# A change to a kernel

A Trainium2 kernel in raw Bass. Each change is traced through the code before it is run; then its result is given, and at the end why.

## The inputs

From the reference program:

~~~python
kernel_name = 'mk_gnn_preln_d4_gnn_r64_3c44a3'
~~~

The reference program's inputs, by name, type and shape:

~~~text
x: float32 [100000, 64]
src: int32 [50000]
dst: int32 [50000]
edge_type_8: int32 [50000]
L0_gnn_W: float32 [64, 64]
L0_gnn_b: float32 [64]
L1_gnn_edge_matrix: float32 [8, 4096]
L1_gnn_w_ih: float32 [192, 64]
L1_gnn_w_hh: float32 [192, 64]
L1_gnn_b_ih: float32 [192]
L1_gnn_b_hh: float32 [192]
L2_gnn_Wq: float32 [64, 256]
L2_gnn_Wk: float32 [64, 256]
L2_gnn_Wv: float32 [64, 256]
L2_gnn_Wo: float32 [256, 64]
L2_gnn_gamma: float32 [64]
L2_gnn_beta: float32 [64]
L3_gnn_W1: float32 [64, 64]
L3_gnn_W2: float32 [64, 64]
~~~

## The kernel

This version passes the check below. Parts that the changes do not touch are left out, as marked.

~~~python
from contextlib import ExitStack
import concourse.bass as bass
from concourse import mybir
F32 = mybir.dt.float32
BF16 = mybir.dt.bfloat16
FP16 = mybir.dt.float16
I32 = mybir.dt.int32
U32 = mybir.dt.uint32
ALU = mybir.AluOpType
ACT = mybir.ActivationFunctionType
AX = mybir.AxisListType
P = 128
# ... lines 13 to 15 left out
DEPTH = 3
# ... lines 17 to 23 left out
        self.sem, self.base = handle, 0
def given(value):
    return not isinstance(value, int) or value > 0
def at(i, q, delta=0):
    return (q + delta) % DEPTH, DEPTH * i + (q + delta), i + (q + delta) // DEPTH + 1
# ... lines 29 to 37 left out
def graph_layers(nc, x, src, dst, edge_type, w0t, b0, at_w, w_iht, w_hht, b_ih, b_hh,
# ... lines 39 to 41 left out
    BATCHES = -(-N // BATCH)
# ... lines 43 to 53 left out
    def dram(name, shape):
        return nc.dram_tensor(name, shape, F32, kind="Internal").ap()
# ... lines 56 to 67 left out
    with whole_kernel:
# ... lines 69 to 133 left out
        ln = [[signal(f"ln{k}_{s}") for s in ("sum", "centred", "squared", "var", "std", "rstd")]
              for k in range(2)]
        h_new = signal("h_new")
# ... lines 137 to 369 left out
        def node_streams(sp, loads, stores, freed, done, behind=2):
            def load(i, q):
# ... lines 372 to 374 left out
                for table, tile in loads:
                    if isinstance(b, int) and b == BATCHES - 1 and table.shape[0] == N:
# ... lines 377 to 379 left out
            def store(i, q):
                slot, b, _ = at(i, q)
                sp.wait_ge(done.sem, done.base + 2 * b + 2)
                for table, tile in stores:
                    if isinstance(b, int) and b == BATCHES - 1 and table.shape[0] == N:
# ... lines 385 to 387 left out
            def body(i, q):
                load(i + (q + 1) // DEPTH, (q + 1) % DEPTH)
                if not isinstance(i, int) or DEPTH * i + q >= behind:
                    store(i + (q - behind) // DEPTH, (q - behind) % DEPTH)
# ... lines 392 to 399 left out
                body(R - 1, q)
            for q in range(DEPTH - behind, DEPTH):
                store(R - 1, q)
            store(R, 0)
            for slot in range(DEPTH):
                sp.wait_ge(stored[slot].sem, stored[slot].base + 16 * len(stores) * (R + (slot == 0)))
        def stored_before(engine, i, q, n_stores):
            slot, _, uses = at(i, q, -DEPTH)
            if given(uses * 16 * n_stores):
                engine.wait_ge(stored[slot].sem, stored[slot].base + uses * 16 * n_stores)
        def node_signals(n_loads, n_stores):
            R = BATCHES // DEPTH
            return ([(loaded[s], 16 * n_loads * (R + (s == 0))) for s in range(DEPTH)]
                    + [(stored[s], 16 * n_stores * (R + (s == 0))) for s in range(DEPTH)])
        LN_SUM, LN_CENTRED, LN_SQUARED, LN_VAR, LN_STD, LN_RSTD = range(6)
        class Norm:
            def __init__(self, k, ctx, pre):
                self.s = ln[k]
                self.sum = sb(f"{pre}_sum", [P, 2, HALF], F32, ctx)
                self.xc = sb(f"{pre}_xc", [P, 2, HALF, F], F32, ctx)
                self.sq = sb(f"{pre}_sq", [P, 2, HALF, F], F32, ctx)
                self.var = sb(f"{pre}_var", [P, 2, HALF], F32, ctx)
                self.std = sb(f"{pre}_std", [P, 2, HALF], F32, ctx)
                self.rstd = sb(f"{pre}_rstd", [P, 2, HALF], F32, ctx)
            def dve_sum(self, dve, n, s, xs):
                dve.tensor_reduce(self.sum[:, s, :], xs, AX.X, ALU.add).then_inc(self.s[LN_SUM].sem, 1)
            def dve_centre(self, dve, n, s, xs):
                dve.wait_ge(self.s[LN_SUM].sem, self.s[LN_SUM].base + n + 1)
                dve.scalar_tensor_tensor(out=self.xc[:, s, :, :], in0=self.sum[:, s, :].unsqueeze(2).to_broadcast([P, HALF, F]),
                                         scalar=-1.0 / F, in1=xs, op0=ALU.mult, op1=ALU.add).then_inc(self.s[LN_CENTRED].sem, 1)
            def act_square(self, act, n, s):
                act.wait_ge(self.s[LN_CENTRED].sem, self.s[LN_CENTRED].base + n + 1)
                if given(n - 1):
                    act.wait_ge(self.s[LN_VAR].sem, self.s[LN_VAR].base + n - 1)
                act.activation(self.sq[:, s, :, :], self.xc[:, s, :, :], ACT.Square, scale=float(F) ** -0.5).then_inc(self.s[LN_SQUARED].sem, 1)
            def dve_var(self, dve, n, s):
                dve.wait_ge(self.s[LN_SQUARED].sem, self.s[LN_SQUARED].base + n + 1)
                dve.tensor_reduce(self.var[:, s, :], self.sq[:, s, :, :], AX.X, ALU.add).then_inc(self.s[LN_VAR].sem, 1)
            def act_std(self, act, n, s):
                act.wait_ge(self.s[LN_VAR].sem, self.s[LN_VAR].base + n + 1)
                if given(n - 1):
                    act.wait_ge(self.s[LN_RSTD].sem, self.s[LN_RSTD].base + n - 1)
                act.activation(self.std[:, s, :], self.var[:, s, :], ACT.Sqrt, bias=eps_t[:, 0:1]).then_inc(self.s[LN_STD].sem, 1)
            def dve_rstd(self, dve, n, s):
                dve.wait_ge(self.s[LN_STD].sem, self.s[LN_STD].base + n + 1)
                dve.reciprocal(self.rstd[:, s, :], self.std[:, s, :]).then_inc(self.s[LN_RSTD].sem, 1)
            def dve_relu(self, dve, n, s, outs, scale=None, ready=None):
                ready = ready or self.s[LN_RSTD]
                dve.wait_ge(ready.sem, ready.base + n + 1)
                scale = self.rstd[:, s, :] if scale is None else scale
                return dve.scalar_tensor_tensor(out=outs, in0=self.xc[:, s, :, :], scalar=0.0,
                                                in1=scale.unsqueeze(2).to_broadcast([P, HALF, F]), op0=ALU.max, op1=ALU.mult)
            def totals(self):
                return [(s, 2 * BATCHES) for s in self.s]
        def gate(engine):
            engine.sem_inc(turn.sem, 1)
        def cols(i, q, s):
            _, b, _ = at(i, q)
            return bass.ds(b * SLOTS + s * HALF, HALF)
        def spread(a):
            return a.unsqueeze(2).to_broadcast([P, HALF, F])
        with ExitStack() as ctx:
            x_in = sb("p0_x", [P, DEPTH, SLOTS * F], F32, ctx)
            h_t = sb("p0_h", [P, DEPTH, SLOTS * F], F32, ctx)
            t_out = sb("p0_t", [P, DEPTH, SLOTS * F], F32, ctx)
            hT = sb("p0_hT", [P, 2, 512], F32, ctx)
            turn_ps = [ps(f"p0_turn{k}", [P, 512], ctx) for k in range(2)]
            lin_ps = [ps(f"p0_lin{k}", [P, 512], ctx) for k in range(2)]
            norm = Norm(0, ctx, "p0")
            block = ctx.enter_context(nc.Block())
            def half(tile, slot, s):
                return halves(tile[:, slot, s * HALF * F:(s + 1) * HALF * F])
            @block.sync
            def _(sp):
                node_streams(sp, [(x, x_in)], [(t0, t_out), (acc0, t_out)], ln[0][LN_CENTRED], t_done)
            @block.vector
            def _(dve):
                def finish(i, q):
                    slot, b, _ = at(i, q)
                    stored_before(dve, i, q, 2)
# ... lines 480 to 492 stand in the diff
                        finish(i + (q - 1) // DEPTH, (q - 1) % DEPTH)
                    for s in range(2):
                        norm.dve_rstd(dve, 2 * b + s, s)
                    if given(2 * (b - DEPTH) + 2):
# ... lines 497 to 502 stand in the diff
            def _(act):
                def body(i, q):
                    _, b, _ = at(i, q)
                    for s in range(2):
                        norm.act_square(act, 2 * b + s, s)
                    for s in range(2):
                        norm.act_std(act, 2 * b + s, s)
                    for s in range(2):
                        act.wait_ge(node_turned.sem, node_turned.base + 2 * b + s + 1)
                        if given(2 * b + s - 1):
                            act.wait_ge(node_out.sem, node_out.base + 2 * b + s - 1)
                        act.activation(hT[:, s, :], turn_ps[s][:, :], ACT.Copy).then_inc(node_copied.sem, 1)
                rounds(act, body, BATCHES)
            @block.tensor
            def _(pe):
                def body(i, q):
                    slot, b, _ = at(i, q)
                    for s in range(2):
                        pe.wait_ge(h_new.sem, h_new.base + 2 * b + s + 1)
                        if given(2 * b + s - 1):
                            pe.wait_ge(node_copied.sem, node_copied.base + 2 * b + s - 1)
                        for k in range(4):
                            at_k = (s * HALF + 2 * k) * F
                            last = pe.transpose(turn_ps[s][:, k * P:(k + 1) * P], h_t[:, slot, at_k:at_k + P], ident[:, :])
                        last.then_inc(node_turned.sem, 1)
                    for s in range(2):
                        pe.wait_ge(node_copied.sem, node_copied.base + 2 * b + s + 1)
                        if given(2 * b + s - 1):
                            pe.wait_ge(t_done.sem, t_done.base + 2 * b + s - 1)
                        pe.matmul(lin_ps[s][:, :], ones3[:, :], b0_parts[:, :], start=True, stop=False, skip_group_check=True)
                        for k in range(4):
                            last = pe.matmul(lin_ps[s][:, k * P:(k + 1) * P], hT[:, s, k * P:(k + 1) * P], w0_pair[:, :],
                                             start=False, stop=k == 3, skip_group_check=True)
                        last.then_inc(node_out.sem, 1)
                rounds(pe, body, BATCHES)
            advance(node_signals(1, 2) + norm.totals()
                    + [(s, 2 * BATCHES) for s in (t_done, h_new, node_turned, node_copied, node_out)])
# ... lines 540 to 546 stand in the diff
                types = sb(f"{pre}_types", [P, DEPTH, TILES], BF16, ctx) if kind == "types" else None
                into_st = sb(f"{pre}_into", [P, DEPTH, TILES], I32, ctx)
                got = [sb(f"{pre}_got{k}", [P, DEPTH, TILES, F], F32, ctx) for k in range(NG)]
                match = sb(f"{pre}_match", [P, DEPTH, TILES, GROUP], BF16, ctx)
                sums = sb(f"{pre}_sums", [P, DEPTH, TILES * F], F32, ctx)
                diag = sb(f"{pre}_diag", [P, TILES, P], BF16, ctx)
                count_ps = ps(f"{pre}_count", [P, TILES], ctx) if find_into else None
                gap = sb(f"{pre}_gap", [P, TILES], F32, ctx)
                move = sb(f"{pre}_move", [P, TILES], F32, ctx)
                rows_ps = ps(f"{pre}_rows", [P, GROUP], ctx)
                sum_ps = ps(f"{pre}_sum", [P, TILES * F], ctx)
                parts = sb(f"{pre}_parts", [P, DEPTH, 3, TILES * F], BF16, ctx)
                rest = sb(f"{pre}_rest", [P, TILES * F], F32, ctx)
                if kind == "types":
                    type_ps = ps(f"{pre}_type", [P, GROUP], ctx)
                    turn_ps = ps(f"{pre}_turn", [F, GROUP], ctx)
                    msgT_ps = ps(f"{pre}_msgTps", [F, GROUP], ctx)
                    msgT = sb(f"{pre}_msgT", [F, GROUP], F32, ctx)
                    msg = ps(f"{pre}_msgps", [P, TILES * F], ctx)
                    hT = sb(f"{pre}_hT", [P, DEPTH, GROUP], F32, ctx)
                    split = sb(f"{pre}_split", [P, DEPTH, TYPES // 2, GROUP], F32, ctx)
                if kind == "attention":
                    turn_ps = ps(f"{pre}_turn", [F, GROUP], ctx)
                    proj_ps = ps(f"{pre}_proj", [P, TILES, 2 * HEADS * F], ctx)
                    hT = sb(f"{pre}_hT", [F, DEPTH, GROUP], F32, ctx)
                    msg = sb(f"{pre}_msg", [P, TILES * F], F32, ctx)
                    prod = sb(f"{pre}_prod", [P, TILES, HEADS, F], F32, ctx)
                    score = sb(f"{pre}_score", [P, TILES, HEADS], F32, ctx)
                    top = sb(f"{pre}_top", [P, TILES], F32, ctx)
                    below = sb(f"{pre}_below", [P, TILES, HEADS], F32, ctx)
                    ex = sb(f"{pre}_ex", [P, TILES, HEADS], F32, ctx)
                    exs = sb(f"{pre}_exs", [P, TILES], F32, ctx)
                    rex = sb(f"{pre}_rex", [P, TILES], F32, ctx)
                    attn = sb(f"{pre}_attn", [P, TILES, HEADS], F32, ctx)
                freed = {None: [rest_left], "types": [turned], "attention": [turned, att[0]]}[kind]
                block = ctx.enter_context(nc.Block())
                def group_cols(g):
                    return bass.ds(g * TILES, TILES)
                def whole(slot):
                    if kind is None:
                        return got[0][:, slot, :, :].rearrange("p t f -> p (t f)")
                    return msg[:, :]
                def there(i, q, delta):
                    g = at(i, q, delta)[1]
                    return not isinstance(g, int) or g < GROUPS
                @block.scalar
                def _(act):
                    def stage_group(i, q, delta):
                        slot, g, uses = at(i, q, delta)
                        if given((uses - 1) * 16 * TILES * NG):
                            act.wait_ge(gathered[slot].sem, gathered[slot].base + (uses - 1) * 16 * TILES * NG)
                        if given(g - DEPTH + 1):
                            act.wait_ge(matched.sem, matched.base + g - DEPTH + 1)
                        if find_into:
                            if given(g - DEPTH + 1):
                                act.wait_ge(into_known.sem, into_known.base + g - DEPTH + 1)
                        gate(act)
                        for k, (_, rows, scale, offset) in enumerate(gathers):
                            act.activation(stage[:, slot, k, :], rows[:, group_cols(g)], ACT.Copy, scale=scale, bias=offset)
                        if kind == "types":
                            act.activation(types[:, slot, :], type_f[:, group_cols(g)], ACT.Copy)
                        act.activation(keys[:, slot, :], key[:, group_cols(g)], ACT.Copy).then_inc(rows_staged.sem, 1)
                    def copy_turned(i, q, delta):
                        slot, g, _ = at(i, q, delta)
                        act.wait_ge(turned.sem, turned.base + g + 1)
                        used = {"types": by_type, "attention": projected}[kind]
                        if given(g - DEPTH + 1):
                            act.wait_ge(used.sem, used.base + g - DEPTH + 1)
                        if kind == "types":
                            act.activation(hT[F:P, slot, :], turn_ps[:, :], ACT.Copy)
                        act.activation(hT[0:F, slot, :], turn_ps[:, :], ACT.Copy).then_inc(turned_copied.sem, 1)
                    def copy_messages(i, q, delta):
                        _, g, _ = at(i, q, delta)
                        act.wait_ge(messages_turned.sem, messages_turned.base + g + 1)
                        if given(g):
                            act.wait_ge(messages.sem, messages.base + g)
                        act.activation(msgT[:, :], msgT_ps[:, :], ACT.Copy).then_inc(messages_copied.sem, 1)
                    def first_two_parts(i, q, delta):
                        slot, g, uses = at(i, q, delta)
                        if kind is None:
                            act.wait_ge(gathered[slot].sem, gathered[slot].base + uses * 16 * TILES * NG)
# ... lines 628 to 635 left out
                    def body(i, q):
                        slot, g, uses = at(i, q)
                        if there(i, q, AHEAD + 1):
                            stage_group(i, q, AHEAD + 1)
                        if kind == "types":
                            first_two_parts(i, q, 0)
                        if kind == "attention":
                            act.wait_ge(att[2].sem, att[2].base + g + 1)
                            act.activation(ex[:, :, :], below[:, :, :], ACT.Exp).then_inc(att[3].sem, 1)
                        if kind and there(i, q, AHEAD):
                            copy_turned(i, q, AHEAD)
                        if kind is None and there(i, q, 1):
                            first_two_parts(i, q, 1)
                        if kind == "attention":
                            first_two_parts(i, q, 0)
                        if given((uses - 1) * 16 * TILES):
                            act.wait_ge(scattered[slot].sem, scattered[slot].base + (uses - 1) * 16 * TILES)
# ... lines 653 to 656 left out
                        if kind == "types" and there(i, q, 1):
# ... lines 658 to 662 left out
                    if kind:
                        copy_turned(0, 0, 0)
                    if kind == "types":
# ... lines 666 to 668 left out
                    if kind is None:
# ... lines 670 to 672 left out
                def _(pool):
                    def gather(i, q):
                        slot, g, uses = at(i, q)
# ... lines 676 to 685 left out
                    def scatter(i, q):
                        slot, g, _ = at(i, q)
                        before, _, uses = at(i, q, -1)
                        pool.wait_ge(sums_copied.sem, sums_copied.base + g + 1)
                        pool.wait_ge(into_staged.sem, into_staged.base + g + 1)
                        if given(uses * 16 * TILES):
                            pool.wait_ge(scattered[before].sem, scattered[before].base + uses * 16 * TILES)
# ... lines 693 to 697 left out
                    def body(i, q):
                        gather(i, q)
                        if not isinstance(i, int) or DEPTH * i + q >= LAG:
                            scatter(i + (q - LAG) // DEPTH, (q - LAG) % DEPTH)
                    rounds(pool, body, GROUPS)
                    R = GROUPS // DEPTH
                    for q in range(DEPTH - LAG, DEPTH):
# ... lines 705 to 708 left out
                def _(pe):
# ... lines 710 to 717 left out
                    def turn_rows(i, q, delta):
                        slot, g, uses = at(i, q, delta)
                        pe.wait_ge(gathered[slot].sem, gathered[slot].base + uses * 16 * TILES * NG)
# ... lines 721 to 781 left out
                    def prepare(i, q, delta):
                        if kind == "types":
                            spread_types(i, q, delta)
                        if kind:
                            turn_rows(i, q, delta)
                        if kind == "attention":
                            project(i, q, delta)
                    def body(i, q):
                        ahead = there(i, q, AHEAD)
                        if kind == "types":
                            turn_messages(i, q)
                        if ahead:
                            spread_keys(i, q, AHEAD)
                            prepare(i, q, AHEAD)
                        if kind != "types":
                            sum_targets(i, q)
                        elif there(i, q, 1):
                            type_messages(i, q, 1)
                        if ahead and find_into:
                            count_earlier(i, q, AHEAD)
                        if kind == "types":
                            sum_targets(i, q)
# ... lines 804 to 807 left out
                    if kind == "types":
# ... lines 809 to 814 left out
                def _(dve):
# ... lines 816 to 850 left out
                    def attend(i, q):
                        slot, g, uses = at(i, q)
                        dve.wait_ge(projected.sem, projected.base + g + 1)
                        dve.wait_ge(gathered[slot].sem, gathered[slot].base + uses * 16 * TILES * NG)
# ... lines 855 to 892 left out
                    def body(i, q):
                        ahead = there(i, q, AHEAD)
                        if find_into and there(i, q, AHEAD - 1):
                            choose_rows(i, q, AHEAD - 1)
                        if kind is None:
                            if ahead:
                                leave_rest(i, q, 1)
                                match_group(i, q, 1)
                                third_part(i, q, 1)
                            return
                        if kind == "attention":
                            attend(i, q)
                        else:
                            leave_rest(i, q, 0)
                        if ahead:
                            match_group(i, q, AHEAD)
                        if kind == "attention":
                            leave_rest(i, q, 0)
                        third_part(i, q, 0)
                        if kind == "types" and ahead:
                            split_types(i, q, AHEAD)
                    match_group(0, 0, 0)
                    if kind is None:
                        leave_rest(0, 0, 0)
                        third_part(0, 0, 0)
                    if kind == "types":
# ... lines 919 to 929 left out
            if kind:
                totals += [(s, GROUPS) for s in (turned, turned_copied, messages)]
            if kind == "types":
                totals += [(s, GROUPS) for s in (types_spread, by_type, messages_turned, messages_copied)]
            if kind == "attention":
# ... lines 935 to 937 left out
        with ExitStack() as ctx:
# ... lines 939 to 946 left out
            def _(sp):
                node_streams(sp, [(x, x_in), (acc0, a_in)], [(x1, x_out), (mh1, mh_out)], x_new, h_new)
            @block.gpsimd
            def _(pool):
                def body(i, q):
                    slot, b, uses = at(i, q)
                    for s in range(2):
                        pool.wait_ge(loaded[slot].sem, loaded[slot].base + 2 * 16 * uses)
                        if given(2 * b + s - 1):
                            pool.wait_ge(x_new.sem, x_new.base + 2 * b + s - 1)
                        gate(pool)
                        pool.tensor_tensor(scaled[:, s, :, :], half(a_in, slot, s), spread(dinv[:, cols(i, q, s)]), ALU.mult).then_inc(mixed.sem, 1)
                rounds(pool, body, BATCHES)
            @block.vector
            def _(dve):
# ... lines 962 to 976 left out
                def new_h(i, q):
# ... lines 978 to 980 left out
                    for s in range(2):
                        o = halves(mh_out[:, slot, s * HALF * 2 * F:(s + 1) * HALF * 2 * F], 2 * F)[:, :, F:2 * F]
                        norm.dve_relu(dve, 2 * b + s, s, o).then_inc(h_new.sem, 1)
                def body(i, q):
                    first = isinstance(i, int) and i == 0 and q == 0
                    before = (i + (q - 1) // DEPTH, (q - 1) % DEPTH)
                    if not first:
                        moments(*before)
                    new_x(i, q)
                    if not first:
                        new_h(*before)
# ... lines 992 to 998 left out
                def body(i, q):
                    _, b, _ = at(i, q)
                    for s in range(2):
                        norm.act_square(act, 2 * b + s, s)
                    for s in range(2):
                        norm.act_std(act, 2 * b + s, s)
                rounds(act, body, BATCHES)
            advance(node_signals(2, 2) + norm.totals() + [(s, 2 * BATCHES) for s in (mixed, x_new, h_new)] + [(step[0], 1)])
        edge_phase("e1", [(mh1_rows, src_row, 2.0, 1.0)], dst_key, dst_into, 2.0, mh1_rows, True, "types")
        QUAD = 4
        with ExitStack() as ctx:
# ... lines 1010 to 1023 left out
            def there(i, q, delta):
                b = at(i, q, delta)[1]
                return not isinstance(b, int) or 0 <= b < BATCHES
# ... lines 1027 to 1029 left out
            def _(sp):
                node_streams(sp, [(x1, x_in), (mh1, mh_in)], [(x2, x_out), (h2, h_out), (acc2, h_out)], x_new, h_new, DEPTH)
            @block.tensor
            def _(pe):
                def turn_quad(i, q, delta, t):
                    slot, b, uses = at(i, q, delta)
                    m = 4 * b + t
                    pe.wait_ge(loaded[slot].sem, loaded[slot].base + 2 * 16 * uses)
# ... lines 1038 to 1043 left out
                def body(i, q):
                    _, b, _ = at(i, q)
                    for t in range(4):
                        m = 4 * b + t
                        if t < 3:
                            turn_quad(i, q, 0, t + 1)
                        elif there(i, q, 1):
                            turn_quad(i, q, 1, 0)
                        pe.wait_ge(node_copied.sem, node_copied.base + m + 1)
                        if given(m - 1):
                            pe.wait_ge(rz_done.sem, rz_done.base + m - 1)
                        if given(m - 1):
                            pe.wait_ge(cand_in.sem, cand_in.base + m - 1)
                        for j in range(2):
                            two = gate_ps[t % 2][:, 2 * j:2 * j + 2, :].rearrange("p k f -> p (k f)")
                            pe.matmul(two, ones3[:, :], gate_b_parts[:, :], start=True, stop=False, skip_group_check=True)
                            for k in (2 * j, 2 * j + 1):
                                last = pe.matmul(gate_ps[t % 2][:, k, :], mhT[:, t % 2, k * P:(k + 1) * P], gate_w[:, :],
                                                 start=False, stop=k % 2 == 1, skip_group_check=True)
                        last.then_inc(node_out.sem, 1)
# ... lines 1064 to 1114 left out
            def _(pool):
                def body(i, q):
                    slot, b, uses = at(i, q)
                    for s in range(2):
                        n = 2 * b + s
                        z = rz[:, slot, s * HALF:(s + 1) * HALF, F:2 * F]
                        c = cand[:, slot, s * HALF:(s + 1) * HALF, :]
                        o = blend[:, slot, s * HALF:(s + 1) * HALF, :]
                        pool.wait_ge(cand_done.sem, cand_done.base + n + 1)
                        if given(n - 2 * DEPTH + 1):
                            pool.wait_ge(x_new.sem, x_new.base + n - 2 * DEPTH + 1)
                        pool.tensor_tensor(o, mh_half(slot, s)[:, :, F:2 * F], c, ALU.subtract).then_inc(diff_done.sem, 1)
                        pool.wait_ge(diff_done.sem, diff_done.base + n + 1)
                        pool.tensor_tensor(o, o, z, ALU.mult).then_inc(blended.sem, 1)
                        pool.tensor_tensor(half(x_in, slot, s), half(x_in, slot, s), c, ALU.add).then_inc(keep.sem, 1)
                rounds(pool, body, BATCHES)
            @block.vector
            def _(dve):
# ... lines 1133 to 1149 left out
                def body(i, q):
# ... lines 1151 to 1172 left out
                    if two:
                        for s in range(2):
                            norm.dve_rstd(dve, 2 * b_2 + s, s)
                        for s in range(2):
                            norm.dve_relu(dve, 2 * b_2 + s, s, half(h_out, slot_2, s)).then_inc(h_new.sem, 1)
                    if one:
                        for s in range(2):
                            if given(2 * b_2 + s + 1):
                                dve.wait_ge(h_new.sem, h_new.base + 2 * b_2 + s + 1)
# ... lines 1182 to 1185 left out
            advance(node_signals(2, 3) + norm.totals()
                    + [(s, 4 * BATCHES) for s in (node_turned, node_copied, node_out, rz_done, reset_done, cand_in)]
                    + [(s, 2 * BATCHES) for s in (cand_done, diff_done, blended, keep, x_new, h_new)])
        edge_phase("e2", [(h2, src_row, 1.0, 0.0), (h2, dst_row, 1.0, 0.0)], dst_key, dst_into, 1.0, acc2, False, "attention")
        with ExitStack() as ctx:
# ... lines 1191 to 1202 left out
            def _(sp):
                node_streams(sp, [(x2, x_in), (acc2, a_in)], [(x3, x_out), (u3, u_out)], x_new, h_new)
            @block.scalar
            def _(act):
                def body(i, q):
                    _, b, _ = at(i, q)
                    if not isinstance(b, int) or b < BATCHES:
                        for s in range(2):
                            norm_a.act_square(act, 2 * b + s, s)
                        for s in range(2):
                            norm_a.act_std(act, 2 * b + s, s)
                    if not isinstance(b, int) or b > 0:
                        for s in range(2):
                            norm_x.act_square(act, 2 * (b - 1) + s, s)
                        for s in range(2):
                            norm_x.act_std(act, 2 * (b - 1) + s, s)
# ... lines 1219 to 1221 left out
            def _(pool):
                def body(i, q):
                    slot, b, uses = at(i, q)
                    pool.wait_ge(loaded[slot].sem, loaded[slot].base + 2 * 16 * uses)
                    for s in range(2):
                        pool.tensor_tensor(half(x_in, slot, s), half(x_in, slot, s), row_of(1), ALU.add).then_inc(x_beta.sem, 1)
                    for s in range(2):
                        n = 2 * b + s
                        pool.wait_ge(norm_a.s[LN_RSTD].sem, norm_a.s[LN_RSTD].base + n + 1)
                        if given(n - 1):
                            pool.wait_ge(x_new.sem, x_new.base + n - 1)
                        pool.tensor_tensor(y[:, s, :, :], norm_a.xc[:, s, :, :], spread(norm_a.rstd[:, s, :]), ALU.mult).then_inc(normed.sem, 1)
                        pool.wait_ge(normed.sem, normed.base + n + 1)
                        pool.tensor_tensor(y[:, s, :, :], y[:, s, :, :], row_of(0), ALU.mult).then_inc(gamma_done.sem, 1)
                rounds(pool, body, BATCHES)
            @block.vector
            def _(dve):
                def second(i, q, part):
                    slot, b, _ = at(i, q)
                    for s in range(2):
# ... lines 1242 to 1260 left out
                        else:
                            norm_x.dve_relu(dve, n, s, half(u_out, slot, s), scale[:, s, :], scale_done).then_inc(h_new.sem, 1)
                def first(i, q, part):
                    slot, b, uses = at(i, q)
                    for s in range(2):
                        n = 2 * b + s
                        if part == 0:
                            dve.wait_ge(loaded[slot].sem, loaded[slot].base + 2 * 16 * uses)
# ... lines 1269 to 1277 left out
                def body(i, q):
                    begun = not (isinstance(i, int) and i == 0 and q == 0)
                    before = (i + (q - 1) // DEPTH, (q - 1) % DEPTH)
                    first(i, q, 1)
                    if begun:
                        second(*before, 0)
                        second(*before, 1)
                    first(i, q, 2)
                    if begun:
                        second(*before, 2)
                    first(i, q, 3)
                    if not isinstance(i, int) or DEPTH * i + q + 1 < BATCHES:
                        first(i + (q + 1) // DEPTH, (q + 1) % DEPTH, 0)
                    if begun:
                        for part in (3, 4, 5, 6):
                            second(*before, part)
# ... lines 1294 to 1297 left out
            advance(node_signals(2, 2) + norm_a.totals() + norm_x.totals()
                    + [(s, 2 * BATCHES) for s in (x_beta, normed, gamma_done, scale_done, x_new, h_new)])
        edge_phase("e3", [(u3, src_row, 1.0, 0.0)], dst_key, dst_into, 1.0, acc3, False, None)
        with ExitStack() as ctx:
# ... lines 1302 to 1318 left out
            def _(pool):
                def body(i, q):
                    slot, b, uses = at(i, q)
                    for s in range(2):
                        n = 2 * b + s
                        pool.wait_ge(loaded[slot].sem, loaded[slot].base + 3 * 16 * uses)
                        if given(n - 1):
                            pool.wait_ge(left.sem, left.base + n - 1)
                        if given(n - 1):
                            pool.wait_ge(node_turned.sem, node_turned.base + n - 1)
                        gate(pool)
                        pool.tensor_tensor(own_a[:, s, :, :], half(a_in, slot, s), spread(inv_s[:, cols(i, q, s)]), ALU.mult).then_inc(acc_scaled.sem, 1)
                        pool.tensor_tensor(both[:, s, :, F:2 * F], half(a_in, slot, s), half(u_in, slot, s), ALU.mult).then_inc(right.sem, 1)
                rounds(pool, body, BATCHES)
            @block.vector
            def _(dve):
# ... lines 1335 to 1344 left out
                def body(i, q):
                    slot, b, uses = at(i, q)
                    dve.wait_ge(loaded[slot].sem, loaded[slot].base + 3 * 16 * uses)
                    for s in range(2):
                        if given(2 * b + s - 1):
                            dve.wait_ge(left.sem, left.base + 2 * b + s - 1)
                        dve.tensor_tensor(own_h[:, s, :, :], half(u_in, slot, s), spread(sqrt_s[:, cols(i, q, s)]), ALU.mult).then_inc(h_scaled.sem, 1)
                    for s in range(2):
                        n = 2 * b + s
                        dve.wait_ge(h_scaled.sem, h_scaled.base + n + 1)
                        dve.wait_ge(acc_scaled.sem, acc_scaled.base + n + 1)
                        if given(n - 1):
                            dve.wait_ge(node_turned.sem, node_turned.base + n - 1)
                        dve.tensor_tensor(both[:, s, :, 0:F], own_h[:, s, :, :], own_a[:, s, :, :], ALU.add).then_inc(left.sem, 1)
                    if not (isinstance(i, int) and i == 0 and q == 0):
                        finish(i + (q - 1) // DEPTH, (q - 1) % DEPTH)
# ... lines 1361 to 1364 left out
                def body(i, q):
                    _, b, _ = at(i, q)
                    for s in range(2):
                        n = 2 * b + s
                        pe.wait_ge(left.sem, left.base + n + 1)
                        pe.wait_ge(right.sem, right.base + n + 1)
                        if given(n - 1):
                            pe.wait_ge(node_copied.sem, node_copied.base + n - 1)
                        for k in range(HALF):
                            last = pe.transpose(turn_ps[s][:, k * P:(k + 1) * P], both[:, s, k, :], ident[:, :])
                        last.then_inc(node_turned.sem, 1)
                    for s in range(2):
                        n = 2 * b + s
                        pe.wait_ge(node_copied.sem, node_copied.base + n + 1)
                        if given(n - 1):
                            pe.wait_ge(lin_copied.sem, lin_copied.base + n - 1)
                        for k in range(HALF):
                            last = pe.matmul(lin_ps[s][:, k * F:(k + 1) * F], bothT[:, s, k * P:(k + 1) * P], w12[:, :], start=True, stop=True)
                        last.then_inc(node_out.sem, 1)
# ... lines 1384 to 1386 left out
                def body(i, q):
                    _, b, _ = at(i, q)
                    for s in range(2):
                        n = 2 * b + s
                        act.wait_ge(node_turned.sem, node_turned.base + n + 1)
                        if given(n - 1):
                            act.wait_ge(node_out.sem, node_out.base + n - 1)
                        act.activation(bothT[:, s, :], turn_ps[s][:, :], ACT.Copy).then_inc(node_copied.sem, 1)
                    for s in range(2):
                        n = 2 * b + s
                        act.wait_ge(node_out.sem, node_out.base + n + 1)
                        if given(n - 1):
                            act.wait_ge(x_new.sem, x_new.base + n - 1)
                        act.activation(leaky[:, s, :], lin_ps[s][:, :], ACT.Copy).then_inc(lin_copied.sem, 1)
                rounds(act, body, BATCHES)
def kernel(x, src, dst, edge_type_8, L0_gnn_W, L0_gnn_b, L1_gnn_edge_matrix, L1_gnn_w_ih, L1_gnn_w_hh,
# ... lines 1403 to 1418 left out
    args = [nc.dram_tensor(k, a.shape, mybir.dt.from_np(a.dtype), kind="ExternalInput").ap() for k, a in arrays.items()]
    result = nc.dram_tensor("out_x", x.shape, mybir.dt.from_np(np.dtype(x.dtype)), kind="ExternalOutput").ap()
# ... lines 1421 to 1423 left out
~~~

## The check

Each version is built for the chip and then run in the instruction-level simulator with its race detector on. The run must end, and the outputs must be finite and agree with the reference within bounds. A version can fail by a data race, a semaphore race, a deadlock, NaN or inf, wrong values, a read of memory that it has not written, or a refusal by the build. The simulator fills memory that was never written with NaN and refuses most reads of bytes that still belong to an earlier tile.

## Change 1, to the kernel above

~~~diff
--- before.py
+++ after.py
@@ -480,13 +480,21 @@
                     for s in range(2):
                         dve.wait_ge(node_out.sem, node_out.base + 2 * b + s + 1)
                         dve.tensor_tensor(half(t_out, slot, s), halves(lin_ps[s][:, :]), spread(dinv[:, cols(i, q, s)]), ALU.mult).then_inc(t_done.sem, 1)
-                def body(i, q):
+                def sums_of(i, q):
                     slot, b, uses = at(i, q)
                     dve.wait_ge(loaded[slot].sem, loaded[slot].base + 16 * uses)
                     for s in range(2):
+                        if given(2 * b + s - 1):
+                            dve.wait_ge(ln[0][LN_CENTRED].sem, ln[0][LN_CENTRED].base + 2 * b + s - 1)
                         norm.dve_sum(dve, 2 * b + s, s, half(x_in, slot, s))
-                    for s in range(2):
+                def body(i, q):
+                    slot, b, _ = at(i, q)
+                    for s in range(2):
+                        if given(2 * b + s - 1):
+                            dve.wait_ge(h_new.sem, h_new.base + 2 * b + s - 1)
                         norm.dve_centre(dve, 2 * b + s, s, half(x_in, slot, s))
+                    if not isinstance(i, int) or DEPTH * i + q + 1 < BATCHES:
+                        sums_of(i + (q + 1) // DEPTH, (q + 1) % DEPTH)
                     for s in range(2):
                         norm.dve_var(dve, 2 * b + s, s)
                     if q or not isinstance(i, int) or i:
@@ -497,6 +505,7 @@
                         dve.wait_ge(node_turned.sem, node_turned.base + 2 * (b - DEPTH) + 2)
                     for s in range(2):
                         norm.dve_relu(dve, 2 * b + s, s, half(h_t, slot, s)).then_inc(h_new.sem, 1)
+                sums_of(0, 0)
                 rounds(dve, body, BATCHES)
                 finish(BATCHES // DEPTH, 0)
             @block.scalar
@@ -540,7 +549,7 @@
         def edge_phase(pre, gathers, key, into, into_scale, table, find_into, kind):
             NG = len(gathers)
             AHEAD = 2 if kind == "types" else 1
-            LAG = AHEAD + 1
+            LAG = DEPTH if kind else 2
             with ExitStack() as ctx:
                 stage = sb(f"{pre}_stage", [P, DEPTH, NG, TILES], I32, ctx)
                 keys = sb(f"{pre}_keys", [P, DEPTH, TILES], F32, ctx)
~~~

### Trace

1. Hunks, in order.
- p0 vector: `sums_of` takes the `loaded` wait and the two `dve_sum` calls, and gains a wait on LN_CENTRED. `body` gains an h_new wait before each centre and calls `sums_of` for the next batch. Touches `x_in`, `norm.sum`, `norm.xc`, LN_SUM, LN_CENTRED and h_new.
- p0 vector prologue: `sums_of(0, 0)` before `rounds`.
- `edge_phase`: `LAG = DEPTH if kind else 2`. With DEPTH 3 this gives types 3 (was 3), attention 3 (was 2), None 2 (was 2). Only e2 changes.

2. Does `sums_of` overwrite `sum[:, s]` under a reader? Sum n writes half s = n % 2, last read by centre n-2. The wait is `LN_CENTRED.base + 2 * b + s - 1`, which is n-1, reached when centre n-2 completes. Batch 0: n=0 gives -1 and n=1 gives 0, no waits. Batch 1: n=2 waits 1, n=3 waits 2, both from centres issued earlier in body(0). Middle, b=4: n=8 waits 7. It closes without a cycle.

3. Is sum n complete before centre n reads it? `dve_centre` keeps `LN_SUM.base + n + 1`. At body(1) four sums have been issued; waits are 3 and 4. The next sums are issued only after these centres, so the count means exactly those writes.

4. The old order put sum n between relu n-2 and centre n, so the LN_SUM wait also covered relu n-2's read of `xc`. The sum now goes ahead of that relu; who protects `xc`? The Trainium skill says consecutive Vector instructions need a semaphore for a same-engine dependency. The new wait `h_new.base + 2 * b + s - 1` is n-1, and relu increments h_new at completion. b=1: waits 1 and 2, from body(0)'s relus, already issued. ScalarE's read of `xc` in `act_square` n-2 came before var, std, rstd and relu n-2 through their waits. Both readers are closed.

5. Other buffers that leaned on the moved sum: `rstd[:, s]` is rewritten by rstd n while relu n-2 may read it; the h_new wait earlier in the same body closes that. `var[:, s]` is rewritten by var n after std n-2 read it; DVE waited `LN_STD.base + n - 1` in rstd n-2. `sq` and `std` keep ScalarE's waits on LN_VAR and LN_RSTD.

6. Can the earlier `loaded` wait hang? SP body b issues load(b+1), then store(b-2). Load(b+1) reuses the slot of b-2 and is gated on `freed`, here LN_CENTRED; the load's wait line is left out. DVE body b needs load(b+1), which lies behind store(b-3), needing t_done of b-3; `finish(b-3)` ran in DVE body b-2. Centres of b-2 are also past. At b=0, SP body(0) begins with load(1), with no earlier use. No cycle.

7. Is `x_in` freed too early? Centre b signals LN_CENTRED and waits for sum b first, so both readers have finished when a reload of that slot is allowed. Sums of b+1 read slot (b+1) % 3 after `16 * uses`.

8. Last trip: `finish(BATCHES // DEPTH, 0)` shows BATCHES = 3R+1. The loop's q=2 at i=R-1 calls `sums_of(R, 0)`, a real batch. At (R, 0), 3R+1 < BATCHES is false, so no extra sum. LN_SUM ends at 2*BATCHES, matching `totals`. `uses` dropped from `body` is not used in its remaining lines.

9. LAG 3 in e2: Pool issues gather(g), then scatter(g-3). Could gather(g) need a later scatter? Its rows come from `stage_group(i, q, AHEAD + 1)`, in ScalarE body(g-2). ScalarE body(g-3) ends with a wait for the slot's previous scatter, g-6, issued by Pool body g-3. `freed` needs turned and att[0] of g-3, which need gather(g-3) and ScalarE work no later than body(g-3). No cycle.

10. Forward side: ScalarE body(g) waits on scatter(g-3), which follows gather(g), staged in body(g-2). Before that it needs `copy_turned` of g+1: Pool reaches gather(g+1) after scatter(g-3), whose sums were copied in body(g-3). `sums` reuse at distance 3 is guarded by `scattered[slot]`. Gathers read h2 and scatters write acc2, so no new DRAM overlap.

11. Bounds: `DEPTH * i + q >= LAG` starts at i=1, q=0 with scatter(0, 0). The tail starts at `DEPTH - LAG` = 0; its body is left out, but it is parametrised the same way and the types phase already drives it at 3. All scatters remain counted.

12. Weighing: no fault found. The riskiest new access is centre n rewriting `xc` without an intervening sum, closed by `dve.wait_ge(h_new.sem, h_new.base + 2 * b + s - 1)`. The remaining doubt is the unseen tail and load lines. The forecast is a pass.

Verdict before the run: it passes the check (chance of passing: 89 in 100).

### Result

The version passed the check.

## Why change 1 passed

A near version failed with a data race:

~~~text
RaceCondition: Single-core race (core 0)
WRITE(p0_xc) without proper synchronization with prior op READ(p0_xc) which is DVE instruction #854, but this WRITE is only synchronized with DVE instructions through #853.
Prior Instruction I-562 : DVE TensorScalarPtr wait:S[ln0_rstd]>=1 out=[dt.float32@p0_h_set:[[3072, 128], [1, 512]]] in=[dt.float32@p0_xc_set:[[1024, 128], [1, 512]], 0, dt.float32@p0_rstd_set:[[16, 128], [1, 8], [0, 64]]] op0=AluOpType.max reverse0=False op1=AluOpType.mult reverse1=False apply_transpose=False is_tensor_scalar_addr=False is_scalar_tensor_tensor=True is_tensor_tensor_scan=False negate_second_output=False  update:S[h_new]++1
[cut]
~~~

From that version to this one:

~~~diff
--- before.py
+++ after.py
@@ -489,6 +489,8 @@
                         norm.dve_sum(dve, 2 * b + s, s, half(x_in, slot, s))
                 def body(i, q):
-                    slot, b, uses = at(i, q)
-                    for s in range(2):
+                    slot, b, _ = at(i, q)
+                    for s in range(2):
+                        if given(2 * b + s - 1):
+                            dve.wait_ge(h_new.sem, h_new.base + 2 * b + s - 1)
                         norm.dve_centre(dve, 2 * b + s, s, half(x_in, slot, s))
                     if not isinstance(i, int) or DEPTH * i + q + 1 < BATCHES:
~~~

The tightest place is the rewrite of `norm.xc[:, s]` by `dve_centre` while `dve_relu` of two halves earlier may still read it. Before the change, `dve_sum` stood between that relu and the centre, and the centre's wait on LN_SUM came after a later instruction of the same engine had finished. With `sums_of` moved ahead of the relus, the LN_SUM count shows only that an instruction issued before them has completed.

The line that keeps it right is `dve.wait_ge(h_new.sem, h_new.base + 2 * b + s - 1)`. For b=1, s=0 it asks for 1, which relu 0 supplies on completion.

The near version lacks that wait; the diff's only other change renames a variable that `body` does not use. Its message names a write of `p0_xc` against a read by DVE instruction #854, synchronised only through #853. The prior instruction I-562 waits `ln0_rstd` >= 1, reads `p0_xc` and `p0_rstd`, writes `p0_h` and increments `h_new`: it is relu 0. The writer is not printed; likely it is centre 2, the first rewrite of that half.

The rule, that program order on the Vector engine does not order such a pair, comes from the message. The skill pages show it measured for read-after-write.

On a chip. No chip run of this version is shown, and a pass in the simulator leaves that open.

The trace in hindsight. The forecast was right, and step 4 decided it: the moved sum had ordered relu's read before the next centre, and the h_new wait replaces that. Its cited skill rule is worded too widely: the skill page states it for a same-engine read-after-write, and this pair is a read followed by a write.

Step 9 is loose in "ScalarE body(g-3) ends with a wait for the slot's previous scatter, g-6, issued by Pool body g-3": the count is right, but lines left out follow the wait in that body, so the print does not show that the body ends there; the printed block after them, `if kind == "types" and there(i, q, 1):`, does not run in e2. The conclusion stands.

Step 6 leaned on the unseen load line, steps 9 and 10 on unseen gather and copy lines, step 11 on the unseen tail. The pass settles those doubts for the simulator only.

To carry over. When a Vector instruction is moved earlier on its own queue, check which later rewrite relied on its completion count to cover an intervening read, and that a wait that covers that reader (here one on its own semaphore) or an explicit drain replaces it.
